# A change to a kernel

A Trainium2 kernel in raw Bass. Each change is traced through the code before it is run; then its result is given, and at the end why.

## The inputs

From the reference program:

~~~python
kernel_name = 'mk_seq_preln_d1_jaxref_r8_1e9da8'
_drawn_inputs = setup_inputs
def setup_inputs(seed: int=0):
    np.random.seed(seed)
    _w = jnp.asarray
    def _L0_attn_setup():
        import jax, jax.numpy as jnp
        import numpy as np
        B, S, D, H = (2, 256, 128, 16)
        DEPTH = D // H
        EPS = 1e-06
        def _split_heads(t):
            b, s, _ = t.shape
            return t.reshape(b, s, H, DEPTH).transpose(0, 2, 1, 3)
        key = jax.random.key(seed)
        ks = jax.random.split(key, 6)
        glorot = lambda k: jax.random.uniform(k, (D, D), jnp.float32, -1.0, 1.0) * np.sqrt(6.0 / (D + D))
        return {'x': jax.random.normal(ks[0], (B, S, D), jnp.float32), 'Wq': glorot(ks[1]), 'bq': jnp.zeros((D,), jnp.float32), 'Wk': glorot(ks[2]), 'bk': jnp.zeros((D,), jnp.float32), 'Wv': glorot(ks[3]), 'bv': jnp.zeros((D,), jnp.float32), 'Wo': glorot(ks[4]), 'bo': jnp.zeros((D,), jnp.float32), 'gamma': jnp.ones((D,), jnp.float32), 'beta': jnp.zeros((D,), jnp.float32)}
    _L0_attn_in = _L0_attn_setup()
    def _L0_ffn_setup():
        import jax, jax.numpy as jnp
        import numpy as np
        CAPACITY_RATIO = 0.75
        key = jax.random.key(seed)
        k1, k2, k3 = jax.random.split(key, 3)
        B, L, D = (4, 1024, 128)
        x = jax.random.normal(k1, (B, L, D), dtype=jnp.float32)
        w_router = jax.random.normal(k2, (D,), dtype=jnp.float32) * 0.02
        w_block = jax.random.normal(k3, (D, D), dtype=jnp.float32) * 0.02
        return {'x': x, 'w_router': w_router, 'w_block': w_block}
    _L0_ffn_in = _L0_ffn_setup()
    _d = {'L0_attn_x': _L0_attn_in['x'], 'L0_attn_Wq': _L0_attn_in['Wq'], 'L0_attn_bq': _L0_attn_in['bq'], 'L0_attn_Wk': _L0_attn_in['Wk'], 'L0_attn_bk': _L0_attn_in['bk'], 'L0_attn_Wv': _L0_attn_in['Wv'], 'L0_attn_bv': _L0_attn_in['bv'], 'L0_attn_Wo': _L0_attn_in['Wo'], 'L0_attn_bo': _L0_attn_in['bo'], 'L0_attn_gamma': _L0_attn_in['gamma'], 'L0_attn_beta': _L0_attn_in['beta'], 'L0_ffn_w_router': _L0_ffn_in['w_router'], 'L0_ffn_w_block': _L0_ffn_in['w_block']}
    _x0 = _d['L0_attn_x']
    _d['L0_attn_x'] = jax.random.normal(jax.random.fold_in(jax.random.key(seed), 1), (4, 1024, 128), dtype=_x0.dtype)
    del _x0
    return _d
def setup_inputs(seed=0):
    import zlib
    import numpy as np
    out = dict(_drawn_inputs(seed))
    spreads = {'L0_attn_bq': (0.0, 0.1),
     'L0_attn_bk': (0.0, 0.1),
     'L0_attn_bv': (0.0, 0.1),
     'L0_attn_bo': (0.0, 0.1),
     'L0_attn_gamma': (1.0, 0.2),
     'L0_attn_beta': (0.0, 0.1)}
    factors = {}
    for name, (base, spread) in spreads.items():
        noise = np.random.default_rng([zlib.crc32(name.encode()), seed]).standard_normal(out[name].shape)
        drawn = base * np.exp(spread * noise) if base else spread * noise
        out[name] = jnp.asarray(drawn.astype(out[name].dtype))
    for name, factor in factors.items():
        out[name] = (out[name] * factor).astype(out[name].dtype)
    return out
~~~

## The kernel

This version passes the check below.

~~~python
from contextlib import ExitStack
import concourse.bass as bass
from concourse import mybir
ALU = mybir.AluOpType
ACT = mybir.ActivationFunctionType
F32 = mybir.dt.float32
BF16 = mybir.dt.bfloat16
I32 = mybir.dt.int32
PLAN = dict(XL=1, FILL=12, CR=12, Y=(3, 3, 3, 3, 3, 2, 3, 2),
    pe=[("th","u",0),("q","u",1),("kv","u",1),("vk","b",5),("M","b",5),("y","u",7),("sr","u",10),("th2","u",9),("rank","r",1),("z","u",9)],
    act=[("chT","u",0),("eq","u",1),("n1","b",-1),("ek","u",1),("seed","b",4),("cM","b",5),("sq","u",2),("cv","u",1),("csr","u",10),("ch2","u",9),("crank","r",1),("yn","u",7),("n3","u",8),("gelu","u",9)],
    dve=[("qh","u",1),("mvk","b",5),("kh","u",1),("n1","b",-2),("kn","b",4),("rs","s",7),("cmp","p",0),("sc","u",9),("merge","r",1)],
    pool=[("ks","u",2),("res","u",7),("xb","u",2),("final","r",2),("ties","r",0)])
P = 128
HEADS, DEPTH = 16, 8
LN_EPS = 1e-5
ATTN_EPS = 1e-6
CAPACITY = 0.75
TH = 4
def preln_linear_attention_mod_ffn(nc, x, wq, bq, wk, bk, wv, bv, wo, bo, gamma, beta, w_router, w_block, out):
    B, L, D = x.shape
    assert D == P and HEADS * DEPTH == D and L % (2 * TH * P) == 0
    T = L // P
    U = B * T // TH
    HW = TH * P
    KEEP = max(1, int(L * CAPACITY))
    assert T == 2 * TH
    KRING = 6
    XL = PLAN["XL"]
    Y_BANKS = PLAN["Y"]
    PIECES = 2 * T
    FILL = PLAN["FILL"]
    CR = PLAN["CR"]
    compare_at, compared_in, left = {}, {}, 0
    i = 0
    last_rs = max(lag for st, k, lag in PLAN["dve"] if st == "rs") + U + XL
    while left < B * PIECES:
        ready = min(B, max(0, (i - CR) // 2 + 1)) * PIECES
        n = min(ready - left, FILL if i < last_rs else PIECES)
        compare_at[i] = list(range(left, left + n))
        left += n
        for b in range(B):
            if left >= (b + 1) * PIECES and b not in compared_in:
                compared_in[b] = i
        i += 1
    ROUNDS = i + 6
    def plan(engine):
        for i in range(ROUNDS):
            for stage, kind, lag in PLAN[engine]:
                if kind == "u" and 0 <= i - lag < U:
                    yield i, stage, i - lag
                if kind == "s" and 0 <= i - lag < U + XL:
                    yield i, stage, i - lag
                if kind == "b" and (i - lag) % 2 == 0 and 0 <= (i - lag) // 2 < B:
                    yield i, stage, (i - lag) // 2
                if kind == "r":
                    for b in range(B):
                        if compared_in[b] + lag == i:
                            yield i, stage, b
                if kind == "p":
                    yield i, stage, i
    x_v = x.rearrange("b (t p) d -> b p t d", p=P)
    out_v = out.rearrange("b (t p) d -> b p t d", p=P)
    with ExitStack() as ctx:
        def sb(name, shape, dt=F32):
            return ctx.enter_context(nc.sbuf_tensor(name, shape, dt))
        def sem(name):
            return ctx.enter_context(nc.semaphore(name))
        x_sb = sb("x_sb", [P, B * T, D])
        norm_sb = sb("norm_sb", [P, B * T, D])
        hT = sb("hT", [P, U, HW])
        qT = sb("qT", [P, U, HW])
        exp_q = sb("exp_q", [P, 2, HW])
        exp_k = sb("exp_k", [P, 2, HW])
        k_sb = sb("k_sb", [P, KRING, TH, D])
        k2_sb = sb("k2_sb", [P, 2, TH * HEADS, DEPTH])
        k_add4 = sb("k_add4", [P, 2, TH * HEADS, 4])
        k_add2 = sb("k_add2", [P, 2, TH * HEADS, 2])
        k_ssq = sb("k_ssq", [P, 2, T * HEADS])
        k_seed = sb("k_seed", [P, 2, T * HEADS])
        k_tmp = sb("k_tmp", [P, T * HEADS])
        k_rnorm = sb("k_rnorm", [P, T * HEADS])
        v_sb = sb("v_sb", [P, KRING, TH, D])
        vk_sb = sb("vk_sb", [P, 2, P])
        M_sb = sb("M_sb", [P, B, P])
        yn_sb = sb("yn_sb", [P, 2, TH, D])
        h2T = sb("h2T", [P, 2, HW])
        g_sb = sb("g_sb", [P, B * T, D])
        s_col = sb("s_col", [P, B * T])
        s_row = sb("s_row", [P, B, T * P])
        beats = sb("beats", [P, 2, T, T * P], BF16)
        ties = sb("ties", [P, 2, T, P], BF16)
        rank_sb = sb("rank_sb", [P, 2, T])
        dropped = sb("dropped", [P, 2, T], I32)
        bn1 = sb("bn1", [P, B, T // 2, 6])
        bn2 = sb("bn2", [P, U + XL, T // 2, 6])
        r1 = sb("r1", [P, B, T])
        var1, root1, root1b = sb("var1", [P, B, T]), sb("root1", [P, B, T]), sb("root1b", [P, B, T])
        bits1 = sb("bits1", [P, B, T], I32)
        shift1 = sb("shift1", [P, B, T])
        r2 = sb("r2", [P, U + XL, T])
        shift2 = sb("shift2", [P, U + XL, T])
        var = sb("var", [P, T])
        root = sb("root", [P, T])
        root2 = sb("root2", [P, T])
        bits = sb("bits", [P, T], I32)
        eps1 = sb("eps1", [P, B, T])
        eps2 = sb("eps2", [P, T])
        ident = sb("ident", [P, P])
        lower = sb("lower", [P, P])
        head_mask = sb("head_mask", [P, P])
        minus1 = sb("minus1", [P, 1])
        ones_col = sb("ones_col", [P, 1], BF16)
        ones3 = sb("ones3", [3, HW], BF16)
        wq_sb = sb("wq_sb", [P, P])
        wkv_sb = sb("wkv_sb", [P, 2 * P])
        wo_sb = sb("wo_sb", [P, P])
        wz_sb = sb("wz_sb", [P, P + 1])
        gamma_sb = sb("gamma_sb", [P, P])
        beta_sb = sb("beta_sb", [P, P])
        bias_f = sb("bias_f", [3, 4 * P])
        bias_cut = sb("bias_cut", [3, 4 * P], BF16)
        minus_later = sb("minus_later", [3, 2])
        bias3 = sb("bias3", [3, 4 * P], BF16)
        bank = ctx.enter_context(nc.psum_tensor("bank", [P, 8, HW], F32))
        Q_BANK = 2
        def kv_ps(u):
            return bank[:, 4:6, :].rearrange("p a (t c) -> p (a t) c", c=2 * P)
        def z_ps():
            return bank[:, 6:8, 0:2 * (P + 1)].rearrange("p a (t c) -> p a t c", c=P + 1)
        x_in = [sem(f"x_in{b}") for b in range(2 * B)]
        wq_in, wkv_in, wo_in, wz_in = sem("wq_in"), sem("wkv_in"), sem("wo_in"), sem("wz_in")
        bias_in, gb_in = sem("bias_in"), sem("gb_in")
        out_stored = sem("out_stored")
        pool_chain = sem("pool_chain")
        dve_chain = sem("dve_chain")
        ident_set, lower_set, mask_set = sem("ident_set"), sem("lower_set"), sem("mask_set")
        dve_const, bias_set = sem("dve_const"), sem("bias_set")
        r1_done, h_done, h_done_act = sem("r1_done"), sem("h_done"), sem("h_done_act")
        t_fulls, t_frees = (sem("t0_full"), sem("t1_full")), (sem("t0_free"), sem("t1_free"))
        vk_full, vk_done = sem("vk_full"), sem("vk_done")
        hT_done, q_full, expq_done, q_done = sem("hT_done"), sem("q_full"), sem("expq_done"), sem("q_done")
        kv_full, expk_done, k_done, k2_done = sem("kv_full"), sem("expk_done"), sem("k_done"), sem("k2_done")
        rnorm_done, kn_done, v_done = sem("rnorm_done"), sem("kn_done"), sem("v_done")
        xb_done = sem("xb_done")
        ssq_done, seed_done, ln_done = sem("ssq_done"), sem("seed_done"), sem("ln_done")
        rstd_step, later_set = sem("rstd_step"), sem("later_set")
        y_full, r2_done, yn_done = sem("y_full"), sem("r2_done"), sem("yn_done")
        x1_done, h2_done = sem("x1_done"), sem("h2_done")
        h2T_done, z_full, gelu_done, s_col_done = sem("h2T_done"), sem("z_full"), sem("gelu_done"), sem("s_col_done")
        beats_done, equal_done, ties_done = sem("beats_done"), sem("equal_done"), sem("ties_done")
        dropped_done, merged, final_done = sem("dropped_done"), sem("merged"), sem("final_done")
        t_at, n_at = {}, [0, 0]
        BANK_OF = {"h": 0, "h2": 0, "M": 1, "s": 1, "r": 1}
        for i, stage, n in plan("pe"):
            use = {"th": "h", "th2": "h2", "vk": "M", "sr": "s", "rank": "r"}.get(stage)
            if use:
                t_at[use, n] = n_at[BANK_OF[use]]
                n_at[BANK_OF[use]] += 1
        copies = [[], []]
        for i, stage, n in plan("act"):
            use = {"chT": "h", "ch2": "h2", "cM": "M", "csr": "s", "crank": "r"}.get(stage)
            if use:
                copies[BANK_OF[use]].append(t_at[use, n])
        assert copies == [list(range(n_at[0])), list(range(n_at[1]))], "order"
        def t_bank(use):
            return bank[:, BANK_OF[use[0]], :]
        def stats(bn, group):
            v = bn[:, group].rearrange("p g (e s) -> p (g e) s", s=3)
            return v[:, :, 1], v[:, :, 2]
        def pairs(ap, g):
            return ap[:, 2 * g:2 * g + 2, :].rearrange("p t d -> p d t")
        block = ctx.enter_context(nc.Block())
        @block.sync
        def _(sp):
            for u in range(U):
                b, a = u // 2, TH * (u % 2)
                if u != 1:
                    sp.dma_start(x_sb[:, TH * u:TH * u + TH, :], x_v[b, :, a:a + TH, :]).then_inc(x_in[u], 16)
                if u == 0:
                    sp.dma_start(wq_sb[:], wq).then_inc(wq_in, 16)
                    sp.dma_start(wkv_sb[:, 0:P], wk).then_inc(wkv_in, 16)
                    sp.dma_start(wkv_sb[:, P:2 * P], wv).then_inc(wkv_in, 16)
            for u in range(U):
                sp.wait_ge(final_done, u + 1)
                b, a = u // 2, TH * (u % 2)
                sp.dma_start(out_v[b, :, a:a + TH, :], g_sb[:, TH * u:TH * u + TH, :]).then_inc(out_stored, 16)
            sp.wait_ge(out_stored, 16 * U)
        @block.gpsimd
        def _(pool):
            chain = [0]
            def link(ins):
                chain[0] += 1
                ins.then_inc(pool_chain, 1)
                pool.wait_ge(pool_chain, chain[0])
            link(nc.gpsimd.memset(ident[:], 0.0))
            nc.gpsimd.affine_select(out=ident[:], in_=ident[:], compare_op=ALU.not_equal, fill=1.0, base=0,
                                    pattern=[[-1, P]], channel_multiplier=1).then_inc(ident_set, 1)
            def masks():
                link(nc.gpsimd.memset(minus_later[:], -1.0))
                nc.gpsimd.affine_select(out=minus_later[:], in_=minus_later[:], compare_op=ALU.is_ge, fill=0.0, base=-1,
                                        pattern=[[-1, 2]], channel_multiplier=1).then_inc(later_set, 1)
                link(nc.gpsimd.memset(lower[:], 1.0))
                nc.gpsimd.affine_select(out=lower[:], in_=lower[:], compare_op=ALU.is_gt, fill=0.0, base=0,
                                        pattern=[[1, P]], channel_multiplier=-1).then_inc(lower_set, 1)
                link(nc.gpsimd.memset(head_mask[:], 1.0))
                link(nc.gpsimd.affine_select(out=head_mask[:], in_=head_mask[:], compare_op=ALU.is_ge, fill=0.0, base=0,
                                             pattern=[[-DEPTH, HEADS], [0, DEPTH]], channel_multiplier=1))
                nc.gpsimd.affine_select(out=head_mask[:], in_=head_mask[:], compare_op=ALU.is_ge, fill=0.0,
                                        base=DEPTH - 1, pattern=[[DEPTH, HEADS], [0, DEPTH]],
                                        channel_multiplier=-1).then_inc(mask_set, 1)
            def key_sums(u):
                s, b = u % 2, u // 2
                pool.wait_ge(k2_done, u + 1)
                k2 = k2_sb[:, s]
                o = k_ssq[:, b % 2, s * TH * HEADS:(s + 1) * TH * HEADS]
                link(nc.gpsimd.tensor_tensor(k_add4[:, s], k2[:, :, 0:4], k2[:, :, 4:8], ALU.add))
                link(nc.gpsimd.tensor_tensor(k_add2[:, s], k_add4[:, s, :, 0:2], k_add4[:, s, :, 2:4], ALU.add))
                if u % 2 == 0 and b >= 2:
                    pool.wait_ge(rnorm_done, b - 1)
                link(nc.gpsimd.tensor_tensor(o, k_add2[:, s, :, 0], k_add2[:, s, :, 1], ALU.add))
                nc.gpsimd.tensor_scalar(o, o, 1.0, ATTN_EPS, ALU.mult, ALU.add).then_inc(ssq_done, 1)
            def add_beta(u):
                pool.wait_ge(h_done_act if u % 2 else h_done, u // 2 + 1)
                if u == 0:
                    pool.wait_ge(gb_in, 32)
                a = TH * u
                nc.gpsimd.tensor_tensor(x_sb[:, a:a + TH], x_sb[:, a:a + TH],
                                        beta_sb[:].unsqueeze(1).to_broadcast([P, TH, D]), ALU.add).then_inc(xb_done, 1)
            def residual(u):
                a = TH * u
                pool.wait_ge(yn_done, u + 1)
                link(nc.gpsimd.tensor_tensor(yn_sb[:, u % 2], yn_sb[:, u % 2],
                                             gamma_sb[:].unsqueeze(1).to_broadcast([P, TH, D]), ALU.mult))
                pool.wait_ge(xb_done, u + 1)
                nc.gpsimd.tensor_tensor(x_sb[:, a:a + TH], x_sb[:, a:a + TH], yn_sb[:, u % 2],
                                        ALU.add).then_inc(x1_done, 1)
            def mask_ties(b):
                if b == 0:
                    pool.wait_ge(lower_set, 1)
                pool.wait_ge(equal_done, b + 1)
                t = ties[:, b % 2]
                nc.gpsimd.tensor_tensor(t, t, lower[:].unsqueeze(1).to_broadcast([P, T, P]), ALU.mult).then_inc(ties_done, 1)
            def final(u):
                a = TH * u
                pool.wait_ge(merged, u // 2 + 1)
                nc.gpsimd.tensor_tensor(g_sb[:, a:a + TH], g_sb[:, a:a + TH], x_sb[:, a:a + TH],
                                        ALU.add).then_inc(final_done, 1)
            masks()
            for i, stage, n in plan("pool"):
                if stage == "final":
                    final(2 * n)
                    final(2 * n + 1)
                else:
                    dict(ks=key_sums, xb=add_beta, res=residual, ties=mask_ties)[stage](n)
        @block.scalar
        def _(act):
            nc.scalar.preload_act_table_set("natural_log_exp_and_others")
            act.dma_start(x_sb[:, TH:T, :], x_v[0, :, TH:T, :]).then_inc(x_in[1], 16)
            for n, vec in enumerate((bq, bk, bv, bo)):
                act.dma_start(bias_f[:, n * P:(n + 1) * P], vec.partition_broadcast(3)).then_inc(bias_in, 16)
            act.dma_start(beta_sb[:], beta.partition_broadcast(P)).then_inc(gb_in, 16)
            act.dma_start(gamma_sb[:], gamma.partition_broadcast(P)).then_inc(gb_in, 16)
            act.dma_start(wo_sb[:], wo).then_inc(wo_in, 16)
            act.dma_start(wz_sb[:, 0:P], w_block).then_inc(wz_in, 16)
            act.dma_start(wz_sb[:, P:P + 1], w_router.unsqueeze(1)).then_inc(wz_in, 16)
            def normalise1(b):
                act.wait_ge(r1_done, 1 if b == 0 else 2)
                for t in range(TH, T):
                    last = nc.scalar.activation(norm_sb[:, T * b + t], x_sb[:, T * b + t], ACT.Identity,
                                                bias=shift1[:, b, t:t + 1], scale=r1[:, b, t:t + 1])
                last.then_inc(h_done_act, 1)
            def copy_hT(u):
                act.wait_ge(t_fulls[BANK_OF["h"]], t_at["h", u] + 1)
                nc.scalar.copy(hT[:, u], t_bank(("h", u))).then_inc(t_frees[0], 1)
            def exp_q_half(u):
                act.wait_ge(q_full, u + 1)
                if u == 0:
                    act.wait_ge(dve_const, 1)
                if u >= 2:
                    act.wait_ge(q_done, u - 1)
                nc.scalar.activation(exp_q[:, u % 2], bank[:, Q_BANK, :], ACT.Exp,
                                     bias=minus1[:, 0:1]).then_inc(expq_done, 1)
            def exp_k_half(u):
                act.wait_ge(kv_full, u + 1)
                if u >= 2:
                    act.wait_ge(k_done, u - 1)
                nc.scalar.activation(exp_k[:, u % 2].rearrange("p (t d) -> p t d", d=D), kv_ps(u)[:, :, 0:P], ACT.Exp,
                                     bias=minus1[:, 0:1]).then_inc(expk_done, 1)
            def copy_v(u):
                act.wait_ge(k_done, u + 1)
                if u >= KRING:
                    act.wait_ge(vk_full, (u - KRING) // 2 + 1)
                nc.scalar.copy(v_sb[:, u % KRING], kv_ps(u)[:, :, P:2 * P]).then_inc(v_done, 1)
            def square_k(u):
                act.wait_ge(k_done, u + 1)
                if u >= 2:
                    act.wait_ge(ssq_done, u - 1)
                nc.scalar.activation(k2_sb[:, u % 2].rearrange("p h e -> p (h e)"),
                                     k_sb[:, u % KRING].rearrange("p t d -> p (t d)"), ACT.Square).then_inc(k2_done, 1)
            def seed_norms(b):
                act.wait_ge(ssq_done, 2 * b + 2)
                if b >= 2:
                    act.wait_ge(rnorm_done, b - 1)
                nc.scalar.activation(k_seed[:, b % 2], k_ssq[:, b % 2], ACT.Ln).then_inc(ln_done, 1)
                act.wait_ge(ln_done, b + 1)
                nc.scalar.activation(k_seed[:, b % 2], k_seed[:, b % 2], ACT.Exp, scale=-0.5).then_inc(seed_done, 1)
            def copy_M(b):
                act.wait_ge(t_fulls[BANK_OF["M"]], t_at["M", b] + 1)
                nc.scalar.copy(M_sb[:, b], t_bank(("M", b))[:, P:2 * P]).then_inc(t_frees[1], 1)
            def y_norm(u):
                act.wait_ge(r2_done, u + 1)
                if u >= 2:
                    act.wait_ge(x1_done, u - 1)
                for t in range(TH):
                    last = nc.scalar.activation(yn_sb[:, u % 2, t], bank[:, Y_BANKS[u], t * P:(t + 1) * P],
                                                ACT.Identity, bias=shift2[:, u, t:t + 1], scale=r2[:, u, t:t + 1])
                last.then_inc(yn_done, 1)
            def normalise3(u):
                act.wait_ge(r2_done, u + XL + 1)
                for t in range(TH):
                    g, c = u + XL, TH + t
                    last = nc.scalar.activation(norm_sb[:, TH * u + t], x_sb[:, TH * u + t], ACT.Identity,
                                                bias=shift2[:, g, c:c + 1], scale=r2[:, g, c:c + 1])
                last.then_inc(h2_done, 1)
            def copy_h2T(u):
                act.wait_ge(t_fulls[BANK_OF["h2"]], t_at["h2", u] + 1)
                if u >= 2:
                    act.wait_ge(z_full, u - 1)
                nc.scalar.copy(h2T[:, u % 2], t_bank(("h2", u))).then_inc(t_frees[0], 1)
            def gelu(u):
                act.wait_ge(z_full, u + 1)
                act.wait_ge(s_col_done, u + 1)
                nc.scalar.activation(g_sb[:, TH * u:TH * u + TH].rearrange("p (a t) d -> p a t d", a=2),
                                     z_ps()[:, :, :, 0:P], ACT.Gelu_apprx_tanh).then_inc(gelu_done, 1)
            def copy_s_row(u):
                act.wait_ge(t_fulls[BANK_OF["s"]], t_at["s", u] + 1)
                a = HW * (u % 2)
                nc.scalar.copy(s_row[:, u // 2, a:a + HW], t_bank(("s", u))).then_inc(t_frees[1], 1)
            def copy_rank(b):
                act.wait_ge(t_fulls[BANK_OF["r"]], t_at["r", b] + 1)
                if b >= 2:
                    act.wait_ge(dropped_done, b - 1)
                nc.scalar.copy(rank_sb[:, b % 2], t_bank(("r", b))[:, 0:T]).then_inc(t_frees[1], 1)
            normalise1(0)
            for i, stage, n in plan("act"):
                if stage == "n1":
                    if n:
                        normalise1(n)
                else:
                    dict(chT=copy_hT, eq=exp_q_half, ek=exp_k_half, seed=seed_norms, cM=copy_M, sq=square_k, cv=copy_v,
                         csr=copy_s_row, ch2=copy_h2T, crank=copy_rank, yn=y_norm, n3=normalise3, gelu=gelu)[stage](n)
        @block.vector
        def _(dve):
            chain = [0]
            def link(ins):
                chain[0] += 1
                ins.then_inc(dve_chain, 1)
                dve.wait_ge(dve_chain, chain[0])
            nc.vector.memset(ones_col[:], 1.0)
            nc.vector.memset(ones3[:], 1.0)
            nc.vector.memset(minus1[:], -1.0).then_inc(dve_const, 1)
            nc.vector.memset(eps1[:], LN_EPS)
            nc.vector.memset(eps2[:, 0:TH], ATTN_EPS)
            link(nc.vector.memset(eps2[:, TH:T], LN_EPS))
            BIAS_STEPS = 6
            rstd_at = [0]
            RSTD_STEPS = 13
            def rstd(n, mean, m2, eps, v, y, t, i, r, shift):
                if n:
                    dve.wait_ge(rstd_step, rstd_at[0])
                if n == 0:
                    ins = nc.vector.scalar_tensor_tensor(out=v, in0=m2, scalar=1.0 / D, in1=eps, op0=ALU.mult, op1=ALU.add)
                elif n == 1:
                    ins = nc.vector.tensor_scalar(i, v.bitcast(I32), 1, None, ALU.logical_shift_right)
                elif n == 2:
                    ins = nc.vector.tensor_scalar(y.bitcast(I32), i, -1.0, float(0x5f3759df), ALU.mult, ALU.add)
                elif n == RSTD_STEPS - 1:
                    ins = nc.vector.scalar_tensor_tensor(out=shift, in0=mean, scalar=-1.0, in1=r, op0=ALU.mult, op1=ALU.mult)
                elif n % 3 == 0:
                    ins = nc.vector.tensor_tensor(t, y, y, ALU.mult)
                elif n % 3 == 1:
                    ins = nc.vector.scalar_tensor_tensor(out=t, in0=t, scalar=-0.5, in1=v, op0=ALU.mult, op1=ALU.mult)
                else:
                    ins = nc.vector.scalar_tensor_tensor(out=r if n == RSTD_STEPS - 2 else y, in0=t, scalar=1.5, in1=y,
                                                         op0=ALU.add, op1=ALU.mult)
                if n < RSTD_STEPS - 1:
                    rstd_at[0] += 1
                    ins.then_inc(rstd_step, 1)
                return ins
            def bn_x(b, g):
                if g % 2 == 0:
                    dve.wait_ge(x_in[2 * b + g // 2], 16)
                return nc.vector.bn_stats(bn1[:, b, g, :], pairs(x_sb, T // 2 * b + g))
            def rstd1(n, b0, b1):
                v = bn1[:, b0:b1].rearrange("p b g (e s) -> p b (g e) s", s=3)
                cols = (a[:, b0:b1] for a in (eps1, var1, root1, root1b, bits1, r1, shift1))
                return rstd(n, v[:, :, :, 1], v[:, :, :, 2], *cols)
            def bias_step(n):
                if n == 0:
                    dve.wait_ge(bias_in, 16 * 4)
                    dve.wait_ge(later_set, 1)
                else:
                    dve.wait_ge(dve_chain, chain[0])
                if n == 0:
                    ins = nc.vector.tensor_scalar(bias_f[:, 0:2 * P], bias_f[:, 0:2 * P], 1.0, None, ALU.add)
                elif n == 5:
                    nc.vector.tensor_copy(bias3[:], bias_f[:]).then_inc(bias_set, 1)
                    return
                elif n % 2:
                    ins = nc.vector.tensor_copy(bias_cut[:], bias_f[:])
                else:
                    ins = nc.vector.scalar_tensor_tensor(out=bias_f[:], in0=bias_cut[:],
                                                         scalar=minus_later[:, n // 2 - 1:n // 2], in1=bias_f[:],
                                                         op0=ALU.mult, op1=ALU.add)
                chain[0] += 1
                ins.then_inc(dve_chain, 1)
            def normalise1(b):
                dve.wait_ge(r1_done, 1 if b == 0 else 2)
                mean, _ = stats(bn1, b)
                for t in range(TH):
                    last = nc.vector.tensor_scalar(norm_sb[:, T * b + t], x_sb[:, T * b + t], mean[:, t:t + 1],
                                                   r1[:, b, t:t + 1], ALU.subtract, ALU.mult)
                last.then_inc(h_done, 1)
            def q_half(u):
                dve.wait_ge(expq_done, u + 1)
                nc.vector.scalar_tensor_tensor(out=qT[:, u], in0=exp_q[:, u % 2], scalar=1.0,
                                               in1=bank[:, Q_BANK, :], op0=ALU.min, op1=ALU.max).then_inc(q_done, 1)
            def k_half(u):
                dve.wait_ge(expk_done, u + 1)
                if u >= KRING:
                    dve.wait_ge(vk_full, (u - KRING) // 2 + 1)
                nc.vector.scalar_tensor_tensor(out=k_sb[:, u % KRING],
                                               in0=exp_k[:, u % 2].rearrange("p (t d) -> p t d", d=D), scalar=1.0,
                                               in1=kv_ps(u)[:, :, 0:P], op0=ALU.min, op1=ALU.max).then_inc(k_done, 1)
            def key_norms(b):
                dve.wait_ge(seed_done, b + 1)
                if b:
                    dve.wait_ge(kn_done, b)
                r, n = k_seed[:, b % 2], k_ssq[:, b % 2]
                link(nc.vector.tensor_tensor(k_tmp[:], r, r, ALU.mult))
                link(nc.vector.scalar_tensor_tensor(out=k_tmp[:], in0=k_tmp[:], scalar=-0.5, in1=n, op0=ALU.mult, op1=ALU.mult))
                nc.vector.scalar_tensor_tensor(out=k_rnorm[:], in0=k_tmp[:], scalar=1.5, in1=r, op0=ALU.add,
                                               op1=ALU.mult).then_inc(rnorm_done, 1)
                dve.wait_ge(rnorm_done, b + 1)
                a = 2 * b % KRING
                k = k_sb[:, a:a + 2].rearrange("p u t (h e) -> p (u t h) e", e=DEPTH)
                nc.vector.tensor_tensor(k, k, k_rnorm[:].unsqueeze(2).to_broadcast([P, T * HEADS, DEPTH]),
                                        ALU.mult).then_inc(kn_done, 1)
            def mask_vk(b):
                if b == 0:
                    dve.wait_ge(mask_set, 1)
                dve.wait_ge(vk_full, b + 1)
                nc.vector.tensor_tensor(vk_sb[:, b % 2], t_bank(("M", b))[:, 0:P], head_mask[:], ALU.mult).then_inc(vk_done, 1)
            def row_stats(s):
                if s < U:
                    dve.wait_ge(y_full, s + 1)
                    y = bank[:, Y_BANKS[s], :].rearrange("p (t d) -> p t d", d=D)
                    for g in range(TH // 2):
                        last = nc.vector.bn_stats(bn2[:, s, g, :], pairs(y, g))
                if s >= XL:
                    u = s - XL
                    dve.wait_ge(x1_done, u + 1)
                    for g in range(TH // 2):
                        last = nc.vector.bn_stats(bn2[:, s, TH // 2 + g, :], pairs(x_sb, TH // 2 * u + g))
                link(last)
            def rstd2(n, s):
                c0, c1 = 0 if s < U else TH, T if s >= XL else TH
                ins = rstd(n, *(a[:, c0:c1] for a in (*stats(bn2, s), eps2, var, root, root2, bits, r2[:, s], shift2[:, s])))
                if n == RSTD_STEPS - 1:
                    ins.then_inc(r2_done, 1)
            def score_cols(u):
                dve.wait_ge(z_full, u + 1)
                nc.vector.tensor_copy(s_col[:, TH * u:TH * u + TH].rearrange("p (a t) -> p a t", a=2),
                                      z_ps()[:, :, :, P]).then_inc(s_col_done, 1)
            def compare(b, n):
                s, J = b % 2, n // 2
                s_J = s_col[:, T * b:T * (b + 1)]
                if n == 0:
                    dve.wait_ge(t_frees[BANK_OF["s"]], t_at["s", 2 * b + 1] + 1)
                    if b >= 2:
                        dve.wait_ge(t_fulls[BANK_OF["r"]], t_at["r", b - 2] + 1)
                    nc.vector.tensor_tensor(ties[:, s], s_row[:, b].rearrange("p (t i) -> p t i", i=P),
                                            s_J.unsqueeze(2).to_broadcast([P, T, P]), ALU.is_equal).then_inc(equal_done, 1)
                elif n % 2:
                    a = P * (J + 1)
                    last = nc.vector.tensor_scalar(beats[:, s, J, 0:a], s_row[:, b, 0:a], s_J[:, J:J + 1], None, ALU.is_lt)
                    if n == PIECES - 1:
                        last.then_inc(beats_done, 1)
                else:
                    a = P * J
                    nc.vector.tensor_scalar(beats[:, s, J - 1, a:], s_row[:, b, a:], s_J[:, J - 1:J], None, ALU.is_le)
            def merge(b):
                dve.wait_ge(t_frees[BANK_OF["r"]], t_at["r", b] + 1)
                nc.vector.tensor_scalar(dropped[:, b % 2], rank_sb[:, b % 2], KEEP - 0.5, None, ALU.is_gt).then_inc(dropped_done, 1)
                dve.wait_ge(dropped_done, b + 1)
                dve.wait_ge(gelu_done, 2 * b + 2)
                nc.vector.copy_predicated(g_sb[:, T * b:T * (b + 1)],
                                          dropped[:, b % 2].unsqueeze(2).to_broadcast([P, T, D]),
                                          norm_sb[:, T * b:T * (b + 1)]).then_inc(merged, 1)
            for g in range(T // 2):
                last = bn_x(0, g)
            link(last)
            for n in range(RSTD_STEPS):
                last = rstd1(n, 0, 1)
            last.then_inc(r1_done, 1)
            normalise1(0)
            for n in range(BIAS_STEPS):
                bias_step(n)
            for b in range(1, B):
                for g in range(T // 2):
                    last = bn_x(b, g)
            link(last)
            for n in range(RSTD_STEPS):
                last = rstd1(n, 1, B)
            last.then_inc(r1_done, 1)
            normalise1(1)
            for i, stage, n in plan("dve"):
                if stage == "n1":
                    if n > 1:
                        normalise1(n)
                elif stage == "rs":
                    row_stats(n)
                    pieces = compare_at.get(i, [])
                    for c in range(max(RSTD_STEPS, len(pieces))):
                        if c < RSTD_STEPS:
                            rstd2(c, n)
                        if c < len(pieces):
                            compare(pieces[c] // PIECES, pieces[c] % PIECES)
                elif stage == "cmp":
                    if i >= last_rs:
                        for p in compare_at.get(i, []):
                            compare(p // PIECES, p % PIECES)
                else:
                    dict(qh=q_half, kh=k_half, kn=key_norms, mvk=mask_vk, sc=score_cols, merge=merge)[stage](n)
        @block.tensor
        def _(pe):
            def take_t(use):
                if t_at[use] >= 1:
                    pe.wait_ge(t_frees[BANK_OF[use[0]]], t_at[use])
            def transpose_h(u):
                pe.wait_ge(h_done_act if u % 2 else h_done, u // 2 + 1)
                if u == 0:
                    pe.wait_ge(ident_set, 1)
                take_t(("h", u))
                for t in range(TH):
                    last = nc.tensor.transpose(t_bank(("h", u))[:, t * P:(t + 1) * P], norm_sb[:, TH * u + t], ident[:])
                last.then_inc(t_fulls[0], 1)
            def q_proj(u):
                pe.wait_ge(t_frees[BANK_OF["h"]], t_at["h", u] + 1)
                if u == 0:
                    pe.wait_ge(wq_in, 16)
                    pe.wait_ge(bias_set, 1)
                    pe.wait_ge(dve_const, 1)
                if u >= 1:
                    pe.wait_ge(q_done, u)
                o = bank[:, Q_BANK, :]
                nc.tensor.matmul(o, wq_sb[:], hT[:, u], start=True, stop=False)
                nc.tensor.matmul(o, bias3[:, 0:P], ones3[:], start=False, stop=True).then_inc(q_full, 1)
            def kv_proj(u):
                if u == 0:
                    pe.wait_ge(wkv_in, 32)
                if u >= 1:
                    pe.wait_ge(v_done, u)
                for t in range(TH):
                    o = kv_ps(u)[:, t, :]
                    nc.tensor.matmul(o, hT[:, u, t * P:(t + 1) * P], wkv_sb[:], start=True, stop=False)
                    last = nc.tensor.matmul(o, ones3[:, 0:P], bias3[:, P:3 * P], start=False, stop=True)
                last.then_inc(kv_full, 1)
            def attention_matrix(b):
                pe.wait_ge(kn_done, b + 1)
                pe.wait_ge(v_done, 2 * b + 2)
                take_t(("M", b))
                o = t_bank(("M", b))
                for t in range(T):
                    u = 2 * b + t // TH
                    last = nc.tensor.matmul(o[:, 0:P], v_sb[:, u % KRING, t % TH], k_sb[:, u % KRING, t % TH], start=(t == 0), stop=(t == T - 1))
                last.then_inc(vk_full, 1)
            def attention_out(b):
                if b == 0:
                    pe.wait_ge(wo_in, 16)
                pe.wait_ge(vk_done, b + 1)
                nc.tensor.matmul(t_bank(("M", b))[:, P:2 * P], vk_sb[:, b % 2], wo_sb[:], start=True, stop=True).then_inc(t_fulls[1], 1)
            def y_half(u):
                b = u // 2
                pe.wait_ge(t_frees[BANK_OF["M"]], t_at["M", b] + 1)
                pe.wait_ge(q_done, u + 1)
                earlier = [w for w in range(u) if Y_BANKS[w] == Y_BANKS[u]]
                if earlier:
                    pe.wait_ge(yn_done, earlier[-1] + 1)
                elif Y_BANKS[u] == Q_BANK:
                    pe.wait_ge(q_done, U)
                elif Y_BANKS[u] in (4, 5):
                    pe.wait_ge(v_done, U)
                for t in range(TH):
                    o = bank[:, Y_BANKS[u], t * P:(t + 1) * P]
                    nc.tensor.matmul(o, qT[:, u, t * P:(t + 1) * P], M_sb[:, b], start=True, stop=False)
                    nc.tensor.matmul(o, hT[:, u, t * P:(t + 1) * P], ident[:], start=False, stop=False)
                    last = nc.tensor.matmul(o, ones3[:, 0:P], bias3[:, 3 * P:4 * P], start=False, stop=True)
                last.then_inc(y_full, 1)
            def transpose_h2(u):
                pe.wait_ge(h2_done, u + 1)
                take_t(("h2", u))
                for t in range(TH):
                    last = nc.tensor.transpose(t_bank(("h2", u))[:, t * P:(t + 1) * P], norm_sb[:, TH * u + t], ident[:])
                last.then_inc(t_fulls[0], 1)
            def z_half(u):
                pe.wait_ge(t_frees[BANK_OF["h2"]], t_at["h2", u] + 1)
                if u == 0:
                    pe.wait_ge(wz_in, 32)
                if u >= 1:
                    pe.wait_ge(gelu_done, u)
                    pe.wait_ge(s_col_done, u)
                for t in range(TH):
                    last = nc.tensor.matmul(z_ps()[:, t // 2, t % 2, :], h2T[:, u % 2, t * P:(t + 1) * P], wz_sb[:],
                                            start=True, stop=True)
                last.then_inc(z_full, 1)
            def score_rows(u):
                pe.wait_ge(s_col_done, u + 1)
                take_t(("s", u))
                for t in range(TH):
                    n = TH * u + t
                    last = nc.tensor.transpose(t_bank(("s", u))[:, t * P:(t + 1) * P],
                                               s_col[:, n:n + 1].to_broadcast([P, P]), ident[:])
                last.then_inc(t_fulls[1], 1)
            def rank(b):
                s = b % 2
                pe.wait_ge(beats_done, b + 1)
                pe.wait_ge(ties_done, b + 1)
                take_t(("r", b))
                o = t_bank(("r", b))
                for i in range(T):
                    for J in range(T):
                        nc.tensor.matmul(o[:, i:i + 1], beats[:, s, J, i * P:(i + 1) * P], ones_col[:],
                                         start=(J == 0), stop=False)
                    last = nc.tensor.matmul(o[:, i:i + 1], ties[:, s, i], ones_col[:], start=False, stop=True)
                last.then_inc(t_fulls[1], 1)
            for i, stage, n in plan("pe"):
                if stage == "vk":
                    attention_matrix(n)
                elif stage == "M":
                    attention_out(n)
                else:
                    dict(th=transpose_h, q=q_proj, kv=kv_proj, y=y_half, sr=score_rows, th2=transpose_h2, z=z_half,
                         rank=rank)[stage](n)
_INS = ['L0_attn_x', 'L0_attn_Wq', 'L0_attn_bq', 'L0_attn_Wk', 'L0_attn_bk', 'L0_attn_Wv', 'L0_attn_bv', 'L0_attn_Wo',
        'L0_attn_bo', 'L0_attn_gamma', 'L0_attn_beta', 'L0_ffn_w_router', 'L0_ffn_w_block']
_OUTS = [((4, 1024, 128), 'float32')]
def kernel(**inputs):
    import numpy as _np
    import concourse.bacc as _bacc
    from concourse import mybir as _mybir
    from concourse.bass_utils import run_bass_kernel_spmd as _run
    nc = _bacc.Bacc("TRN2", target_bir_lowering=False, num_devices=1)
    arrays, args = {}, []
    for name in _INS:
        a = _np.ascontiguousarray(inputs[name])
        arrays[f"in_{name}_dram"] = a
        args.append(nc.dram_tensor(f"in_{name}_dram", a.shape, _mybir.dt.from_np(a.dtype), kind="ExternalInput").ap())
    for i, (shape, dtype) in enumerate(_OUTS):
        dt = _mybir.dt.from_np(_np.dtype(dtype))
        args.append(nc.dram_tensor(f"out_{i}_dram", shape, dt, kind="ExternalOutput").ap())
    preln_linear_attention_mod_ffn(nc, *args)
    r = _run(nc, [arrays], core_ids=[0])
    got = tuple(r.results[0][f"out_{i}_dram"] for i in range(len(_OUTS)))
    return got[0]
~~~

## The check

Each version is built for the chip and then run in the instruction-level simulator with its race detector on. The run must end, and the outputs must be finite and agree with the reference within bounds. A version can fail by a data race, a semaphore race, a deadlock, NaN or inf, wrong values, a read of memory that it has not written, or a refusal by the build. The simulator fills memory that was never written with NaN and refuses most reads of bytes that still belong to an earlier tile. The race detector takes semaphore waits and drains, with what follows from them, as order. Queue order serves between TensorE's matmuls and transposes, except in the row-tile case below; on another engine it does not order a compute instruction's write after an earlier compute instruction's read, whatever the distance. It also counts as data races, when nothing orders them, two engines on one PSUM bank and 32-partition quadrant, reads included; two matmuls from different row tiles of one tiling mode into one bank and quadrant; and two Pool instructions in which different Q7 cores both read or both write the same 16 partitions, the cores being counted from each operand's start partition. A wait on an engine's compute instruction covers its earlier compute instructions. Most reads of SBUF or PSUM bytes last written under another tensor's name are refused, padding included.

## Change 1, to the kernel above

~~~diff
--- before.py
+++ after.py
@@ -6,10 +6,10 @@
 F32 = mybir.dt.float32
 BF16 = mybir.dt.bfloat16
 I32 = mybir.dt.int32
-PLAN = dict(XL=1, FILL=12, CR=12, Y=(3, 3, 3, 3, 3, 2, 3, 2),
-    pe=[("th","u",0),("q","u",1),("kv","u",1),("vk","b",5),("M","b",5),("y","u",7),("sr","u",10),("th2","u",9),("rank","r",1),("z","u",9)],
-    act=[("chT","u",0),("eq","u",1),("n1","b",-1),("ek","u",1),("seed","b",4),("cM","b",5),("sq","u",2),("cv","u",1),("csr","u",10),("ch2","u",9),("crank","r",1),("yn","u",7),("n3","u",8),("gelu","u",9)],
-    dve=[("qh","u",1),("mvk","b",5),("kh","u",1),("n1","b",-2),("kn","b",4),("rs","s",7),("cmp","p",0),("sc","u",9),("merge","r",1)],
+PLAN = dict(XL=2, FILL=12, CR=12, CS=2, Y=(3, 3, 3, 3, 3, 2, 3, 2),
+    pe=[("th","u",0),("q","u",1),("kv","u",1),("vk","b",5),("M","b",5),("y","u",7),("sr","u",11),("th2","u",10),("rank","r",1),("z","u",10)],
+    act=[("chT","u",0),("eq","u",1),("n1","b",-1),("ek","u",1),("seed","b",4),("cM","b",5),("sq","u",2),("cv","u",1),("csr","u",11),("ch2","u",10),("crank","r",1),("yn","u",7),("n3","u",9),("gelu","u",10)],
+    dve=[("rs","s",7),("r1","1",1),("qh","u",1),("kh","u",1),("re","p",0),("mvk","b",5),("n1","b",-2),("kn","b",4),("cmp","p",0),("sc","u",10),("merge","r",1)],
     pool=[("ks","u",2),("res","u",7),("xb","u",2),("final","r",2),("ties","r",0)])
 P = 128
 HEADS, DEPTH = 16, 8
@@ -57,6 +57,8 @@
                     for b in range(B):
                         if compared_in[b] + lag == i:
                             yield i, stage, b
+                if kind == "1" and i == lag:
+                    yield i, stage, 0
                 if kind == "p":
                     yield i, stage, i
     x_v = x.rearrange("b (t p) d -> b p t d", p=P)
@@ -193,13 +195,15 @@
                 chain[0] += 1
                 ins.then_inc(pool_chain, 1)
                 pool.wait_ge(pool_chain, chain[0])
+            for n, vec in enumerate((bq, bk, bv, bo)):
+                pool.dma_start(bias_f[:, n * P:(n + 1) * P], vec.partition_broadcast(3)).then_inc(bias_in, 16)
             link(nc.gpsimd.memset(ident[:], 0.0))
             nc.gpsimd.affine_select(out=ident[:], in_=ident[:], compare_op=ALU.not_equal, fill=1.0, base=0,
                                     pattern=[[-1, P]], channel_multiplier=1).then_inc(ident_set, 1)
+            link(nc.gpsimd.memset(minus_later[:], -1.0))
+            nc.gpsimd.affine_select(out=minus_later[:], in_=minus_later[:], compare_op=ALU.is_ge, fill=0.0, base=-1,
+                                    pattern=[[-1, 2]], channel_multiplier=1).then_inc(later_set, 1)
             def masks():
-                link(nc.gpsimd.memset(minus_later[:], -1.0))
-                nc.gpsimd.affine_select(out=minus_later[:], in_=minus_later[:], compare_op=ALU.is_ge, fill=0.0, base=-1,
-                                        pattern=[[-1, 2]], channel_multiplier=1).then_inc(later_set, 1)
                 link(nc.gpsimd.memset(lower[:], 1.0))
                 nc.gpsimd.affine_select(out=lower[:], in_=lower[:], compare_op=ALU.is_gt, fill=0.0, base=0,
                                         pattern=[[1, P]], channel_multiplier=-1).then_inc(lower_set, 1)
@@ -257,15 +261,13 @@
         def _(act):
             nc.scalar.preload_act_table_set("natural_log_exp_and_others")
             act.dma_start(x_sb[:, TH:T, :], x_v[0, :, TH:T, :]).then_inc(x_in[1], 16)
-            for n, vec in enumerate((bq, bk, bv, bo)):
-                act.dma_start(bias_f[:, n * P:(n + 1) * P], vec.partition_broadcast(3)).then_inc(bias_in, 16)
             act.dma_start(beta_sb[:], beta.partition_broadcast(P)).then_inc(gb_in, 16)
             act.dma_start(gamma_sb[:], gamma.partition_broadcast(P)).then_inc(gb_in, 16)
             act.dma_start(wo_sb[:], wo).then_inc(wo_in, 16)
             act.dma_start(wz_sb[:, 0:P], w_block).then_inc(wz_in, 16)
             act.dma_start(wz_sb[:, P:P + 1], w_router.unsqueeze(1)).then_inc(wz_in, 16)
             def normalise1(b):
-                act.wait_ge(r1_done, 1 if b == 0 else 2)
+                act.wait_ge(r1_done, min(b + 1, 3))
                 for t in range(TH, T):
                     last = nc.scalar.activation(norm_sb[:, T * b + t], x_sb[:, T * b + t], ACT.Identity,
                                                 bias=shift1[:, b, t:t + 1], scale=r1[:, b, t:t + 1])
@@ -416,7 +418,7 @@
                 chain[0] += 1
                 ins.then_inc(dve_chain, 1)
             def normalise1(b):
-                dve.wait_ge(r1_done, 1 if b == 0 else 2)
+                dve.wait_ge(r1_done, min(b + 1, 3))
                 mean, _ = stats(bn1, b)
                 for t in range(TH):
                     last = nc.vector.tensor_scalar(norm_sb[:, T * b + t], x_sb[:, T * b + t], mean[:, t:t + 1],
@@ -503,30 +505,56 @@
             link(last)
             for n in range(RSTD_STEPS):
                 last = rstd1(n, 0, 1)
+                if 5 <= n < 5 + BIAS_STEPS and PLAN.get("BI", 1):
+                    bias_step(n - 5)
             last.then_inc(r1_done, 1)
             normalise1(0)
-            for n in range(BIAS_STEPS):
-                bias_step(n)
-            for b in range(1, B):
-                for g in range(T // 2):
-                    last = bn_x(b, g)
+            for g in range(T // 2):
+                last = bn_x(1, g)
             link(last)
             for n in range(RSTD_STEPS):
-                last = rstd1(n, 1, B)
+                last = rstd1(n, 1, 2)
+                if n < BIAS_STEPS and not PLAN.get("BI", 1):
+                    bias_step(n)
             last.then_inc(r1_done, 1)
             normalise1(1)
+            pend = []
+            todo = []
+            def steps(k):
+                for _ in range(k):
+                    if pend:
+                        f, a = pend.pop(0)
+                        f(*a)
+                        if todo:
+                            p = todo.pop(0)
+                            compare(p // PIECES, p % PIECES)
+            def r1_step(n):
+                last = rstd1(n, 2, B)
+                if n == RSTD_STEPS - 1:
+                    last.then_inc(r1_done, 1)
             for i, stage, n in plan("dve"):
+                if stage not in ("rs", "re", "r1"):
+                    steps(PLAN["CS"])
                 if stage == "n1":
                     if n > 1:
                         normalise1(n)
+                elif stage == "r1":
+                    steps(99)
+                    for b in range(2, B):
+                        for g in range(T // 2):
+                            last = bn_x(b, g)
+                    link(last)
+                    pend += [(r1_step, (c,)) for c in range(RSTD_STEPS)]
                 elif stage == "rs":
+                    steps(99)
                     row_stats(n)
-                    pieces = compare_at.get(i, [])
-                    for c in range(max(RSTD_STEPS, len(pieces))):
-                        if c < RSTD_STEPS:
-                            rstd2(c, n)
-                        if c < len(pieces):
-                            compare(pieces[c] // PIECES, pieces[c] % PIECES)
+                    todo += compare_at.get(i, [])
+                    pend += [(rstd2, (c, n)) for c in range(RSTD_STEPS)]
+                elif stage == "re":
+                    steps(99)
+                    while todo:
+                        p = todo.pop(0)
+                        compare(p // PIECES, p % PIECES)
                 elif stage == "cmp":
                     if i >= last_rs:
                         for p in compare_at.get(i, []):
~~~

### Trace

1. The hunks, in order.
 - PLAN: XL 1→2, which resizes `bn2`, `r2` and `shift2`. CS=2 is added. sr, csr, th2, ch2, z, gelu, sc and n3 each move one round later. The dve list is reordered to rs, r1, qh, kh, re, mvk, n1, kn, cmp, sc, merge.
 - `plan`: a kind "1" yields once, at i == lag.
 - Pool: the four `bias_f` DMAs (`bias_in`) move here from scalar, and `minus_later` moves ahead of `masks`.
 - Scalar and vector `normalise1`: the wait becomes `r1_done >= min(b + 1, 3)`.
 - Vector start: bias steps run inside the first rstd1, and statistics are split into batches 0, 1 and 2..3.
 - Vector loop: `pend`/`todo` spread rstd2, the late rstd1 and compares over other stages.

2. Sizes. B=4, T=8, U=8. `bn2` grows by 4·6·4 = 96 bytes a partition, and `r2` and `shift2` by 32 each. The growth is 160 bytes, so no space sum is needed. `last_rs` = 7+8+2 = 17, and rs covers s = 0..9 in rounds 7..16.

3. Bias on the Pool queue. Do the reads in `bias_step` still follow the writes? Step 0 has `dve.wait_ge(bias_in, 16 * 4)` and `dve.wait_ge(later_set, 1)`. All four DMAs add 16, so only completion of all of them gives 64. `minus_later` is written by a linked memset and then by the affine_select that increments `later_set`. Pool waits on nothing from Vector before these, so there is no cycle. A plain DMA from Pool is legal by the Trainium skill's DMA engines page.

4. Bias steps inside rstd1, n = 5..10. Steps 1 to 5 wait `dve_chain >= chain[0]`, and steps 0 to 4 each add one to it. `bias_cut` and `bias_f` therefore alternate with a wait between each pair. `rstd_step` is a separate counter, and rstd's wait uses `rstd_at[0]`, which bias steps do not touch. `last` after the loop is still the n=12 instruction, so `r1_done` becomes 1 from the right place.

5. `r1_done`. It reaches 1, 2 and then 3 at `if n == RSTD_STEPS - 1: last.then_inc(r1_done, 1)`. Vector normalise1(2) runs in round 2 and Scalar's in round 3. r1 is queued in round 1: `bn_x` for b = 2, 3, `link(last)`, thirteen steps in pend. Two run before qh(0), two before kh(0), and "re" in that same round flushes the other nine. Normalise1(2) then waits for 3, which has been issued earlier on its own queue. This closes.

6. Shared scratch `var`, `root`, `root2`, `bits`. Could a new rstd n=0 overwrite `var` while an old step reads it? The last reader of `var` is n=10. The n=12 step waits `rstd_step` for n=11, and with it the earlier instructions. `steps(99)` empties pend before another set is queued, so two sets never mix.

7. The new vector order, traced for the first trip of rs. Round 7 on Vector yields rs with s = 7-7 = 0, ahead of everything else in that round. `row_stats(0)` begins with `dve.wait_ge(y_full, s + 1)`, so it needs y_full ≥ 1.

8. Who raises y_full to 1? Only `y_half(0)` on TensorE, in round 7 (lag 7). TensorE's list puts `("vk","b",5),("M","b",5)` before `("y","u",7)`. In round 7, (7-5)%2 = 0 and (7-5)//2 = 1, so vk(1) and M(1) precede y(0) on that queue.

9. M(1) is `attention_out(1)`, with `pe.wait_ge(vk_done, b + 1)`, that is vk_done ≥ 2. The only increments of `vk_done` are in `mask_vk`. On Vector mvk has lag 5: mvk(0) in round 5 and mvk(1) in round 7. In round 7 it now stands after rs, qh, kh and re, so vk_done is 1 when Vector reaches row_stats(0).

10. Does anything let either side past? A wait on a queue holds what follows it there, so Vector stops at y_full ≥ 1 with mvk(1) behind it. TensorE stops at vk_done ≥ 2 with y_half(0) behind it. Before the edit the order was qh, mvk, kh, n1, kn, rs, so mvk(1) preceded the wait. `steps` cannot help: it only runs queued rstd and compare steps, and row_stats is called directly. The cycle is row_stats(0) → y_half(0) → attention_out(1) → mask_vk(1) → row_stats(0).

11. Is round 7 reached at all? In round 5, M(0) needs vk_done ≥ 1, and mvk(0) in round 5 has no rs before it, since rs starts at 7. For TensorE's round 7, q(6) needs q_done 6 (qh(5), round 6), and kv(6) needs v_done 6, from cv(5) after kh(5), both round 6. vk(1) needs kn_done 2: kn(1) falls in Vector round 6 (lag 4). It also needs v_done ≥ 4 and bank 1 freed by cM(0) in round 5. All are met, so TensorE does arrive at M(1) and stick there.

12. Remaining places, briefly. With XL=2, `normalise3(u)` waits r2_done ≥ u+3 and reads group u+2, matching row_stats. compare_at gives 12, 4, 12, 4, 12, 4, 16 over rounds 12..18, 64 in all, and sr(1)/csr(1) fall in round 12 beside compare(0,0). None of this is reached.

13. Weighing. Startup and round 1 show no unordered access, and every new operand appears legal. The wait cycle in round 7 depends only on the issue order of the two queues, so it holds on every schedule. The forecast is that the run stops there with Vector and TensorE waiting on each other.

Verdict before the run: it deadlocks (chance of passing: 2 in 100).

### Result

The version deadlocked.

~~~text
DeadlockException: Deadlock detected!
simulate(): machine quiescent with 22 timeline(s) still parked — deadlock:
  core 0 I-1367: parked on SemWait { wait: SyncWait { sync_type: semaphore, id: 130, ant_name: Some("vk_done"), wait_mode: sem_ge_imm, wait_value: Some(2), wait_reg: None }, receive_overhead_ns: 29 }
  core 0 I-154: parked on SemWait { wait: SyncWait { sync_type: semaphore, id: 138, ant_name: Some("k2_done"), wait_mode: sem_ge_imm, wait_value: Some(6), wait_reg: None }, receive_overhead_ns: 35 }
  core 0 I-369: parked on SemWait { wait: SyncWait { sync_type: semaphore, id: 126, ant_name: Some("t1_full"), wait_mode: sem_ge_imm, wait_value: Some(2), wait_reg: None }, receive_overhead_ns: 8 }
  core 0 I-63: parked on SemWait { wait: SyncWait { sync_type: semaphore, id: 162, ant_name: Some("final_done"), wait_mode: sem_ge_imm, wait_value: Some(1), wait_reg: None }, receive_overhead_ns: 0 }
[cut]
~~~

## Trying a fix

Steps 7 to 10 found it. The parked wait "vk_done" for 2 is attention_out(1); mask_vk(1) is held behind row_stats(0) on Vector, which likely waits for y_full. A repair must issue mvk before rs in each round. Putting it first keeps the rest of the new order.

~~~diff
--- before.py
+++ after.py
@@ -10,5 +10,5 @@
     pe=[("th","u",0),("q","u",1),("kv","u",1),("vk","b",5),("M","b",5),("y","u",7),("sr","u",11),("th2","u",10),("rank","r",1),("z","u",10)],
     act=[("chT","u",0),("eq","u",1),("n1","b",-1),("ek","u",1),("seed","b",4),("cM","b",5),("sq","u",2),("cv","u",1),("csr","u",11),("ch2","u",10),("crank","r",1),("yn","u",7),("n3","u",9),("gelu","u",10)],
-    dve=[("rs","s",7),("r1","1",1),("qh","u",1),("kh","u",1),("re","p",0),("mvk","b",5),("n1","b",-2),("kn","b",4),("cmp","p",0),("sc","u",10),("merge","r",1)],
+    dve=[("mvk","b",5),("rs","s",7),("r1","1",1),("qh","u",1),("kh","u",1),("re","p",0),("n1","b",-2),("kn","b",4),("cmp","p",0),("sc","u",10),("merge","r",1)],
     pool=[("ks","u",2),("res","u",7),("xb","u",2),("final","r",2),("ties","r",0)])
 P = 128
~~~

With mvk first, mask_vk(1) needs only vk_full 2, whose TensorE predecessors use Vector work of earlier rounds; attention_out(1), copy_M(1) and y_half(0) then run and raise y_full. The previous round's re leaves pend empty, so the steps call before mvk does nothing. The later rounds were hidden by the stop: the r2_done lag, the compares and the one-round shifts could still fail, but their waits recount as satisfiable. Chance of passing: 85 in 100.

The patched version passed the check.

The run confirms that the patched version completes and passes; it was not run on a chip. The patch cures the fault. It gives up only `rs` at the head of the round: in rounds 7, 9 and 11 `row_stats` now stands behind `mask_vk`. "A repair must issue mvk before rs" is too strong: by the code, `y` before `vk` on TensorE would also break the cycle. The unprinted wait on `y_full` was a marked guess. In Vector's patched list `rs` still stands ahead of `qh`, `kh`, `n1` and `kn`, but what TensorE needs from these before `y` comes from earlier rounds.

## Why change 1 failed

The deciding rule is in the code: a wait holds what follows it on its queue. Before the change `mvk` stood ahead of `rs`, so `mask_vk(1)` was issued before Vector waited on `y_full`. The Trainium skill's page on debugging hangs lists an unsatisfiable set of dependencies or semaphore waits as a usual cause of a hang, so a chip would hang too (not run).

The trace in hindsight. The forecast was right. Steps 7 to 10 decide it: the wait on `y_full`, the order of TensorE's round 7, the place of `mask_vk(1)`, and the closed cycle. Step 11 shows that round 7 is reached. Recounted: rs in rounds 7 to 16, 160 bytes of growth, nine steps left for `re`, and pieces 12, 4, 12, 4, 12, 4, 16, which sum to 64. The patched version keeps the bias DMAs on Pool, the split rstd1 and XL=2, and its pass agrees with steps 3 to 6 and 12, though no run tested any of these alone.

To carry over. When stages are reordered within one engine's round, list for each wait moved earlier the increments now behind it on that queue, and check whether the producer of that wait needs one of them, directly or through waits on other queues.
